# The helped tile's prefetch: the fetch schedule, the scratch views it uses, the index loads and the choice of the matmul operand

A Trainium2 kernel in raw Bass, reviewed for correctness before it was run.

## The reference

~~~python
import numpy as np
import jax
import jax.numpy as jnp
def _softmax(x, axis=-1):
    return jax.nn.softmax(x, axis=axis)
def _gelu(x):
    return jax.nn.gelu(x, approximate=True)
def _silu(x):
    return jax.nn.silu(x)
def _sigmoid(x):
    return jax.nn.sigmoid(x)
def _layernorm(x, axis=-1, eps=1e-05):
    m = jnp.mean(x, axis=axis, keepdims=True)
    v = jnp.var(x, axis=axis, keepdims=True)
    return (x - m) / jnp.sqrt(v + eps)
def _scatter_add(tgt, idx, src, axis=0):
    return tgt.at[idx].add(src)
def _segment_sum(src, seg, n):
    return jax.ops.segment_sum(src, seg, n)
kernel_name = 'mk_gnn_resnorm_d1_gnn_r8_3a8f78'
def setup_inputs(seed: int=0):
    np.random.seed(seed)
    _w = jnp.asarray
    def _rec_inputs():
        import jax
        import jax.numpy as jnp
        _gk = jax.random.key(seed)
        x = -8.776e-05 + 1 * jax.random.normal(jax.random.fold_in(_gk, 1), (6250, 256), jnp.float32)
        _s = jax.random.randint(jax.random.fold_in(_gk, 2), (100000,), 0, 6250, jnp.int32)
        _d = jax.random.randint(jax.random.fold_in(_gk, 3), (100000,), 0, 6250, jnp.int32)
        _loop = jnp.arange(6250, dtype=jnp.int32)
        src = jnp.concatenate([_s, _d, _loop])
        dst = jnp.concatenate([_d, _s, _loop])
        _o = jnp.argsort(dst, stable=True)
        src = src[_o]
        dst = dst[_o]
        edge_type_16 = jax.random.randint(jax.random.fold_in(_gk, 12), (206250,), 0, 16, jnp.int32)
        edge_weight1 = jax.random.uniform(jax.random.fold_in(_gk, 13), (206250, 1), jnp.float32, 0.0, 0.999998)
        return (x, src, dst, edge_type_16, edge_weight1)
    x, src, dst, edge_type_16, edge_weight1 = _rec_inputs()
    def _L0_gnn_setup():
        import jax, jax.numpy as jnp
        import numpy as np
        N_NODES = 2500
        N_EDGES = 40000
        NUM_RELS = 16
        IN_FEAT = 256
        OUT_FEAT = 256
        key = jax.random.key(seed)
        k_h, k_w, k_n, k_s, k_d, k_r = jax.random.split(key, 6)
        h = jax.random.normal(k_h, (N_NODES, IN_FEAT), dtype=jnp.float32)
        weight = jax.random.normal(k_w, (NUM_RELS, IN_FEAT, OUT_FEAT), dtype=jnp.float32)
        norm = jax.random.uniform(k_n, (N_EDGES, 1), dtype=jnp.float32)
        src = jax.random.randint(k_s, (N_EDGES,), 0, N_NODES, dtype=jnp.int32)
        dst = jax.random.randint(k_d, (N_EDGES,), 0, N_NODES, dtype=jnp.int32)
        rel_type = jax.random.randint(k_r, (N_EDGES,), 0, NUM_RELS, dtype=jnp.int32)
        return {'h': h, 'weight': weight, 'norm': norm, 'src': src, 'dst': dst, 'rel_type': rel_type}
    _L0_gnn_all = _L0_gnn_setup()
    _L0_gnn_in = {k: v for k, v in _L0_gnn_all.items() if k in ('weight',)}
    del _L0_gnn_all
    return {'x': x, 'src': src, 'dst': dst, 'edge_type_16': edge_type_16, 'edge_weight1': edge_weight1, 'L0_gnn_weight': _L0_gnn_in['weight']}
def reference(x, src, dst, edge_type_16, edge_weight1, L0_gnn_weight):
    import jax
    import jax.numpy as jnp
    def _L0_gnn_ref(h, weight, norm, src, dst, rel_type):
        import jax, jax.numpy as jnp
        import numpy as np
        N_NODES = 2500
        N_EDGES = 40000
        NUM_RELS = 16
        IN_FEAT = 256
        OUT_FEAT = 256
        transformed = jnp.einsum('ni,rio->rno', h, weight)
        msg = transformed[rel_type, src] * norm
        out = jax.ops.segment_sum(msg, dst, num_segments=h.shape[0])
        return out
    x = _layernorm(x + _L0_gnn_ref(x, L0_gnn_weight, edge_weight1, src, dst, edge_type_16), axis=-1)
    return x
_drawn_inputs = setup_inputs
def setup_inputs(seed=0):
    import zlib
    import numpy as np
    out = dict(_drawn_inputs(seed))
    spreads = {}
    factors = {}
    for name, (base, spread) in spreads.items():
        noise = np.random.default_rng([zlib.crc32(name.encode()), seed]).standard_normal(out[name].shape)
        drawn = base * np.exp(spread * noise) if base else spread * noise
        out[name] = jnp.asarray(drawn.astype(out[name].dtype))
    for name, factor in factors.items():
        out[name] = (out[name] * factor).astype(out[name].dtype)
    return out
~~~

## The kernel before

This version passed the check below.

Parts that the change does not touch are left out, as marked.

~~~python
from collections import namedtuple
from contextlib import ExitStack
from itertools import count
from math import ceil, sqrt
import concourse.bass as bass
from concourse import mybir
ALU = mybir.AluOpType
ACT = mybir.ActivationFunctionType
AX_X = mybir.AxisListType.X
F32 = mybir.dt.float32
F32R = mybir.dt.float32r
I32 = mybir.dt.int32
P = 128
EPS = 1e-5
SB = 128
UNIT = 1
SPREAD = 3.9
def windows(nodes, edges):
    degree = edges / nodes
    sigma = sqrt(degree)
    tiles = ceil((degree * SB + SPREAD * sigma * sqrt(SB)) / P)
    spans = []
# ... lines 23 to 42 left out
def build(nc, x, src, dst, rel, norm, weight, out):
    N, F = x.shape
    E = src.shape[0]
    R = weight.shape[0]
    KH = F // P
    NB = ceil(N / SB)
    LAST = N - (NB - 1) * SB
    WIN = windows(N, E)
    CT = len(WIN)
    CE = CT * P
    GN = 512 // R
    GROUPS = SB // GN
    OPEN = 2
    RING = 11
    PARTS = ceil(N / GN)
    PT = 10
    BT = GROUPS * PT
    PART_EDGES = PT * P
    SHARED = 6
    DEGREE = E / N
    WMAX = max(end - first for first, end in WIN) * R
    FIRST_ENDS = (4, 9, 13, 17, 22, 26, 30, 34)
    SROW = 330
    SROWS = E // SROW
    SP = 125
    SC = SROWS // SP
    PACK = 125
    BOUNDS = PARTS - GROUPS
    HALF = BOUNDS // 2
    FIRST_AT, TOTAL_AT = 16, 212
    PAD_DST = 1 << 19
    assert FIRST_ENDS[-1] == CT - 1 <= BT - 1 and GROUPS % OPEN == 0 and PARTS == GROUPS * NB
    assert SROWS * SROW == E and SP * SC == SROWS and 2 * HALF == BOUNDS <= 192 and E % PACK == 0
    plan = [[Step(t, t, first, end, [(g, max(first, g * GN), min(end, (g + 1) * GN)) for g in range(GROUPS)
                                     if first < (g + 1) * GN and end > g * GN])
             for t, (first, end) in enumerate(WIN)]]
    for b in range(1, NB):
        steps = []
        for s in range(GROUPS):
            part, base = GROUPS * b + s, GN * s
            if part > GROUPS:
                steps.append(Step(PT * s, BT + s, base - SHARED, base, [(part - 1, base - SHARED, base)]))
            for j, (first, end) in enumerate(part_windows(DEGREE, min(GN, N - GN * part), PT)):
                steps.append(Step(PT * s + j, PT * s + j, base + first, base + end,
                                  [(part, base + first, base + end)]))
        plan.append(steps)
    LAST_TILES = len([1 for step in plan[NB - 1] if step.row >= BT - PT and step.column < BT])
    length = [len(steps) for steps in plan] + [BT, BT]
    start_of = [sum(length[:b]) for b in range(NB + 3)]
    flat = [(b, step) for b in range(NB) for step in plan[b]]
    opens, closes, row_done = {}, {}, {}
    for n, (b, step) in enumerate(flat):
        row_done[b, step.row] = n
        for part, _, _ in step.parts:
            opens.setdefault(part, n)
            closes[part] = n
    ends = [n for n, (b, step) in enumerate(flat)
            if (step.row in FIRST_ENDS if b == 0 else step.column >= BT or step.row % PT == 4) or n == len(flat) - 1]
    ends_before = [sum(1 for end in ends if end < n) for n in range(len(flat))]
    EVAC_LAG = 4
    HELPED = [b for b in range(4, NB - 1) if b % 3 == 1]
    HELPED_ROW = BT - PT + 6
    AT_ONCE = 8
    FETCH = (8, 40, 16, 40, 24)
    SLOTS = 3
    CONVERT, TURN, COPY, KEYS = range(4)
    FIRST_PREPARE = (14, 15, 16, 17)
    SECOND_PREPARE = (1, 2, 4, 6)
    PREPARE = (18, 21, 26, 31)
    AHEAD = 2
    SEEK_ROW, SEEK_GATHER, SEEK_EDGE, SEEK_TURN, SEEK_TABLE, SEEK_COUNTS, SEEK_COPY = 2, 8, 10, 9, 11, 12, 13
    WEIGHTS_AT = {12 + n * 23 // R: n for n in range(R)}
    WEIGHTS_BEFORE = 2
    SURE = 8
    CONFIRM = 3
    PRODUCT_FROM = 6
    NORM_AT = 10
    ENDED_AT, TOTAL_STEP, FLAG_AT = 12, 14, 18
    def products_at(b, t):
        if b == NB - 1:
            return 2 if PRODUCT_FROM <= t < PRODUCT_FROM + KH * R // 2 else 0
        def upto(t):
            return 0 if t < PRODUCT_FROM else ceil(KH * R * (t - PRODUCT_FROM + 1) / (length[b] - PRODUCT_FROM))
        return upto(t) - upto(t - 1)
    DIRECT = 4
    ET = 125
    NT = E // ET
    NR = 125
    NN = N // NR
    assert NT * ET == E and NN * NR == N and KH * P == F and ET <= P
    acc = nc.dram_tensor("acc", [N, F], F32, kind="Internal").ap()
    packed = nc.dram_tensor("packed", [4, E + PART_EDGES], I32, kind="Internal").ap()
    norm_i = norm.rearrange("e a -> (e a)").bitcast(I32)
    with ExitStack() as ctx:
        def sb(name, shape, dt=F32):
            return ctx.enter_context(nc.sbuf_tensor(name, shape, dt))
        fast = ExitStack()
        def sbf(name, shape, dt=F32):
            return fast.enter_context(nc.sbuf_tensor(name, shape, dt))
        def sem(name):
            return ctx.enter_context(nc.semaphore(name))
        ident = sb("ident", [P, P])
        earlier = sb("earlier", [P, P])
        rel_iota = sb("rel_iota", [P, R])
        eps_col = sb("eps_col", [P, 1])
        ones = sb("ones", [P, 1])
        bound_col = sb("bound_col", [P, 2])
        sample_i = sb("sample_i", [P, SC], I32)
        sample = sb("sample", [P, SC])
        below = sb("below", [P, SC, BOUNDS])
        hit_row = sb("hit_row", [P, 2])
        hit_row_i = sb("hit_row_i", [P, 2], I32)
        hit_cnt = sb("hit_cnt", [P, 2])
        first_edge = sb("first_edge", [P, 2])
        first_i = sb("first_i", [1, BOUNDS], I32)
        tiles_row = sb("tiles_row", [1, BOUNDS])
        tiles_i = sb("tiles_i", [1, BOUNDS], I32)
        tiles_of = sb("tiles_of", [P, BOUNDS])
        ones_row = sb("ones_row", [1, P])
        pad_i = sb("pad_i", [64, 2, PART_EDGES // 64], I32)
        raw = sb("raw", [BT, 4, P], I32)
        raw_f = sb("raw_f", [BT, 3, P])
        meta = sb("meta", [P, SLOTS, 4, BT])
        idx = sb("idx", [P, SLOTS, BT], I32)
        key_a = sb("key_a", [P, BT])
        key_all = sb("key_all", [P, BT])
# ... lines 169 to 171 left out
        tile_no = sb("tile_no", [P, PT])
        hits = sb("hits", [P, 1])
        total = sb("total", [P, 1])
        first_base = sb("first_base", [P, CT])
        first_width = sb("first_width", [P, CT])
        win_base = sb("win_base", [P, BT + GROUPS])
        win_width = sb("win_width", [P, BT + GROUPS])
        block_base = sb("block_base", [P, NB + 1])
        col_iota = sb("col_iota", [P, WMAX])
        rows = sb("rows", [P, BT, F])
        spread = sb("spread", [P, RING, WMAX])
        xr = sb("xr", [P, F])
        direct_idx = sb("direct_idx", [P, DIRECT], I32)
        z_rows = sb("z_rows", [P, 3, F])
        z, z_own, z_out = (z_rows[:, n, :] for n in range(3))
        z_stat = sb("z_stat", [P, 6])
        z_mv = sb("z_mv", [P, 2])
        z_std = sb("z_std", [P, 1])
        z_rstd = sb("z_rstd", [P, 1])
        flag_f = sb("flag_f", [1, 1])
        flag_i = sb("flag_i", [1, 1], I32)
        w_raw = sb("w_raw", [P, 2, KH, F])
        w_parts = sbf("w_parts", [P, R, KH, 2, F], F32R)
        a_hi = sbf("a_hi", [P, 2, KH, R, SB], F32R)
        a_lo = sbf("a_lo", [P, 2, KH, R, SB], F32R)
        fast.close()
        w_sb = sb("w_sb", [P, R, KH, F])
        g_src = sb("g_src", [P, 1], I32)
        g_dst = sb("g_dst", [P, 1], I32)
        g_rel = sb("g_rel", [P, 1], I32)
        g_norm = sb("g_norm", [P, 1])
        g_dstf = sb("g_dstf", [P, 1])
        g_relf = sb("g_relf", [P, 1])
        g_dstw = sb("g_dstw", [P, P])
        g_rows = sb("g_rows", [P, F])
        g_cur = sb("g_cur", [P, F])
        g_msg = sb("g_msg", [P, F])
        g_msgT = sb("g_msgT", [P, KH, P])
        g_mask = sb("g_mask", [P, R])
        g_y = sb("g_y", [P, F])
        g_eq = sb("g_eq", [P, P])
        g_dup = sb("g_dup", [P, P])
        g_ndup = sb("g_ndup", [P, 1])
        g_to = sb("g_to", [P, 1])
        g_toi = sb("g_toi", [P, 1], I32)
        n_stat = sb("n_stat", [P, 6])
        n_mv = sb("n_mv", [P, 2])
        n_std = sb("n_std", [P, 1])
        n_rstd = sb("n_rstd", [P, 1])
        n_out = sb("n_out", [P, F])
        ps_a = ctx.enter_context(nc.psum_tensor("ps_a", [P, OPEN, KH, GN * R], F32))
        ps_m = ctx.enter_context(nc.psum_tensor("ps_m", [P, 512], F32))
        ps_i = ctx.enter_context(nc.psum_tensor("ps_i", [P, 512], F32))
        ps_z = ctx.enter_context(nc.psum_tensor("ps_z", [P, 2, 512], F32))
        spare = rows[:, CT:BT, :].rearrange("p t f -> p (t f)")
        hit_dst = spare[:, 0:2 * SROW].bitcast(I32).rearrange("p (q e) -> p q e", q=2)
        bound_row, first_tile, first_near = (spare[:, n:n + BOUNDS]
                                             for n in range(2 * SROW, 2 * SROW + 3 * BOUNDS, BOUNDS))
        near_rows = below[:, 0:2, :].rearrange("p c b -> p (c b)")[:, 0:F]
        near_src = below[0:1, 2, 0:P].bitcast(I32)
        hit_cmp = z_rows.rearrange("p n f -> p (n f)")[:, 0:2 * SROW].rearrange("p (q e) -> p q e", q=2)
        ps_f = ps_m[:, 256:512]
        iota = ps_i[:, 0:WMAX]
        ps_t = ps_m[:, 0:KH * P].rearrange("p (k e) -> p k e", k=KH)
        ps_d = ps_z[:, 1, 0:P]
        ps_r = ps_a[:, :, 0, :]
        ps_s = ps_z[:, 0, 0:F]
        general_weights_in = sem("general_weights_in")
        constants_made = sem("constants_made")
        acc_filled = sem("acc_filled")
        general_started = sem("general_started")
        tile_edges_in = sem("tile_edges_in")
        src_rows_in = sem("src_rows_in")
        dst_rows_in = sem("dst_rows_in")
        messages_turned = sem("messages_turned")
        messages_copied = sem("messages_copied")
        relation_multiplied = sem("relation_multiplied")
        relation_added = sem("relation_added")
        sums_made = sem("sums_made")
        rows_updated = sem("rows_updated")
        rows_stored = sem("rows_stored")
        general_steps = sem("general_steps")
        norm_rows_in = sem("norm_rows_in")
        norm_deviation_made = sem("norm_deviation_made")
        norm_variance_made = sem("norm_variance_made")
        norm_rows_made = sem("norm_rows_made")
        norm_rows_stored = sem("norm_rows_stored")
        tile_ended = sem("tile_ended")
        ticks = sem("ticks")
        samples_in = sem("samples_in")
        edges_packed = sem("edges_packed")
        padding_made = sem("padding_made")
        samples_compared = sem("samples_compared")
        samples_counted = sem("samples_counted")
        hit_row_made = sem("hit_row_made")
        hit_row_in = sem("hit_row_in")
        first_edge_made = sem("first_edge_made")
        first_edge_turned = sem("first_edge_turned")
        first_edges_ready = sem("first_edges_ready")
        tile_counts_made = sem("tile_counts_made")
        tile_counts_ready = sem("tile_counts_ready")
        tile_counts_spread = sem("tile_counts_spread")
        tile_counts_copied = sem("tile_counts_copied")
        edges_in = sem("edges_in")
        direct_idx_in = sem("direct_idx_in")
        edges_converted = sem("edges_converted")
        edges_turned = sem("edges_turned")
        edges_copied = sem("edges_copied")
        keys_made = sem("keys_made")
        spreads_made = sem("spreads_made")
        tiles_summed = sem("tiles_summed")
        a_upper_made = sem("a_upper_made")
        products_made = sem("products_made")
        own_rows_in = sem("own_rows_in")
        residual_added = sem("residual_added")
        upper_added = sem("upper_added")
        variance_steps = sem("variance_steps")
        deviation_made = sem("deviation_made")
# ... lines 290 to 310 left out
        G = slice(0, ET)
# ... lines 312 to 317 left out
        def signals(n):
            return ends_before[n] + 1 if n >= 0 else 0
        def prepared(b, t, step):
            if b == 0:
                return [1] if t == FIRST_PREPARE[step] else []
            found = [2] if b == 1 and t == SECOND_PREPARE[step] else []
            if t == PREPARE[step] and 3 <= b + AHEAD < NB:
                found.append(b + AHEAD)
            return found
        evacuated_at = {}
        for part, n in closes.items():
            evacuated_at.setdefault(n, []).append(part)
        def columns(b):
            return CT if b == 0 else BT
        def own_tiles(b):
            return [step.row for step in plan[b] if step.column < BT and not helped(b, step.row)]
        def helped(b, row):
            return b in HELPED and row == HELPED_ROW
        def pair(row):
            return row // PT * (SURE // 2) + row % PT // 2
        def is_late(b, row):
            return row % PT >= SURE or (b == 0 and row == CT - 1)
        upto, so_far = {}, {}
        for b in range(NB):
            for row in own_tiles(b):
                if not is_late(b, row):
                    so_far[pair(row)] = so_far.get(pair(row), 0) + 16
            for row in own_tiles(b):
                upto[b, row] = so_far.get(pair(row), 0)
        def arrives(b, row):
            return late_in[row // PT] if is_late(b, row) else rows_in[pair(row)]
        def arrival(b, row):
            if is_late(b, row):
                return late_in[row // PT], 16 if row == CT - 1 else 32
            return rows_in[pair(row)], upto[b, row]
        def fast_sync(sp):
            def load_edges(b):
                for s in range(GROUPS):
                    n = GROUPS * (b - 1) + s
                    first = sp.value_load(first_i[0:1, n:n + 1], min_val=0, max_val=E)
                    sp.dma_start(raw[PT * s:PT * s + PT, :, :],
                                 packed[:, bass.ds(first, PART_EDGES)].rearrange("a (j p) -> j a p", p=P)).then_inc(
                                     edges_in, 16)
            def open_tile(b):
                if b > HELPED[0]:
                    sp.wait_ge(tiles_summed, signals(row_done[b - 3, HELPED_ROW]))
                n = GROUPS * b - 1
                first = sp.value_load(first_i[0:1, n:n + 1], min_val=0, max_val=E)
                sp.dma_start(near_src[:, :], packed[0:1, bass.ds(first + HELPED_ROW % PT * P, P)]).then_inc(
                    near_src_in, 16)
                sp.wait_ge(near_src_in, 16 * (HELPED.index(b) + 1))
            def fetch_rows(b, chunk):
                tile = next((h for h in HELPED if h - 3 <= b < h), None)
                stage = {(-3, 1): 0, (-2, 0): 1, (-2, 1): 2, (-1, 0): 3, (-1, 1): 4}.get((b - tile, chunk)) if tile else None
                if stage is None:
                    return
                if stage == 0:
                    open_tile(tile)
                for p in range(sum(FETCH[:stage]), sum(FETCH[:stage + 1]), AT_ONCE):
                    _, found = nc.values_load_multi_w_load_instructions(
                        near_src[0:1, p:p + AT_ONCE], engines=[mybir.EngineType.SP], min_val=0, max_val=N - 1)
                    for q, row in enumerate(found):
                        sp.dma_start(near_rows[p + q:p + q + 1, :], x[bass.ds(row, 1), :]).then_inc(
                            near_rows_in[HELPED.index(tile) % 2], 16)
            def raw_left(b):
                sp.wait_ge(edges_converted, b)
                sp.wait_ge(edges_turned, b)
            def load_weights(n):
                if n >= 2:
                    sp.wait_ge(w_lower_made, n - 1)
                sp.dma_start(w_raw[:, n % 2, :, :], weight[n, :, :].rearrange("(k p) n -> p k n", p=P)).then_inc(
                    weights_in[n % 2], 16)
            sp.dma_start(direct_idx[:, :], src[0:DIRECT * P].rearrange("(j p) -> p j", p=P),
                         allow_slow_non_contiguous=True).then_inc(direct_idx_in, 16)
            for a, v in enumerate((src, dst, rel, norm_i)):
                sp.dma_start(raw[0:CT, a, :], v[0:CE].rearrange("(j p) -> j p", p=P)).then_inc(edges_in, 16)
            sp.dma_start(sample_i[0:SP, :], dst.rearrange("(p c e) -> p c e", c=SC, e=SROW)[:, :, 0],
                         allow_slow_non_contiguous=True).then_inc(samples_in, 16)
            sp.dma_start(xr[:, :], x[0:SB, :]).then_inc(own_rows_in, 16)
            for n in range(WEIGHTS_BEFORE):
                load_weights(n)
            sp.wait_ge(first_edges_ready, 1)
            sp.wait_ge(edges_packed, 8 * 16)
            raw_left(1)
            load_edges(1)
            for n in range(WEIGHTS_BEFORE, R):
                load_weights(n)
            raw_left(2)
            load_edges(2)
            raw_left(3)
            load_edges(3)
            for b in range(1, NB):
                if b + 3 < NB:
                    raw_left(b + 3)
                    load_edges(b + 3)
                fetch_rows(b, 0)
                sp.wait_ge(rows_normalised, b)
                rows_of = min(SB, N - b * SB)
                sp.dma_start(out[(b - 1) * SB:b * SB, :], z_out[:, :]).then_inc(rows_out, 16)
                sp.dma_start(xr[0:rows_of, :], x[b * SB:b * SB + rows_of, :]).then_inc(own_rows_in, 16)
                fetch_rows(b, 1)
            sp.wait_ge(rows_normalised, NB)
            EVEN = LAST // 16 * 16
            sp.dma_start(out[(NB - 1) * SB:N - LAST + EVEN, :], z_out[0:EVEN, :]).then_inc(rows_out, 16)
            sp.dma_start(out[N - LAST + EVEN:N, :], z_out[EVEN:LAST, :]).then_inc(rows_out, 16)
            flag = uncounted(sp)
            sp.wait_ge(rows_out, (NB + 1) * 16)
            return flag
        def fast_pool(pool):
            pool.memset(ident[:, :], 0.0).then_inc(constants_made, 1)
            pool.iota(bound_row[:, :], [[GN, BOUNDS]], base=SB, channel_multiplier=0,
                      allow_small_or_imprecise_dtypes=True).then_inc(constants_made, 1)
            pool.iota(bound_col[:, :], [[GN * HALF, 2]], base=SB, channel_multiplier=GN,
                      allow_small_or_imprecise_dtypes=True).then_inc(constants_made, 1)
            pool.wait_ge(constants_made, 3)
            pool.affine_select(out=ident[:, :], in_=ident[:, :], compare_op=ALU.not_equal, fill=1.0,
                               base=0, pattern=[[-1, P]], channel_multiplier=1).then_inc(constants_made, 1)
            pool.iota(tile_no[:, :], [[1, PT]], base=0, channel_multiplier=0,
                      allow_small_or_imprecise_dtypes=True).then_inc(constants_made, 1)
# ... lines 437 to 442 left out
            for width, t0, t1 in runs([(step.end - step.first) * R for step in plan[0]]):
                pool.memset(first_width[:, t0:t1], float(width)).then_inc(window_widths_made, 1)
            gathered = [pool.alloc_register(f"gathered{s}") for s in range(GROUPS)]
            def gather(b, row, arrived):
                index = direct_idx[:, row:row + 1] if b == 0 and row < DIRECT else idx[:, b % SLOTS, row:row + 1]
                pool.indirect_dma_start(rows[:, row, :], None, x,
                                        bass.IndirectOffsetOnAxis(ap=index, axis=0)).then_inc(arrived, 16)
            def confirm(s):
                pool.wait_ge(late_in[s], gathered[s])
                pool.sem_inc(optional_rows_in, 1)
            def buffers_left(b, row):
# ... lines 454 to 456 left out
            def gather_first():
# ... lines 458 to 468 left out
                for s in range(GROUPS):
                    pool.reg_mov(gathered[s], 32 if PT * s + PT <= CT else 16)
            def gather_block(b):
                pool.wait_ge(keys_made, b + 1)
                for row in own_tiles(b):
# ... lines 474 to 481 left out
                    elif j == SURE:
                        tiles = pool.value_load(tiles_i[0:1, n:n + 1], min_val=-BOUNDS * P, max_val=BOUNDS * P)
                        with pool.If(tiles > SURE):
                            gather(b, row, late_in[s])
                            pool.reg_add(gathered[s], gathered[s], 16)
                            with pool.If(tiles > SURE + 1):
                                gather(b, row + 1, late_in[s])
                                pool.reg_add(gathered[s], gathered[s], 16)
            gather_first()
            pool.wait_ge(tile_counts_ready, 1)
            for b in range(1, NB):
                gather_block(b)
        def fast_vector(dve):
# ... lines 495 to 499 left out
            def seek_samples():
                dve.wait_ge(samples_in, 16)
                done(dve.tensor_copy(sample[0:SP, :], sample_i[0:SP, :]))
                for c in range(SC):
                    dve.tensor_scalar(below[0:SP, c, :], bound_row[0:SP, :], sample[0:SP, c:c + 1], None,
                                      ALU.is_gt).then_inc(samples_compared, 1)
            B = slice(0, HALF)
# ... lines 507 to 641 left out
            for base, t0, t1 in first_runs:
                dve.memset(first_base[:, t0:t1], float(base - 1)).then_inc(window_bases_made, 1)
            dve.memset(spare[:, 2 * SROW + BOUNDS:], 0.0).then_inc(window_bases_made, 1)
            dve.memset(total[:, :], 0.0).then_inc(window_bases_made, 1)
            dve.memset(ones_row[:, :], 1.0).then_inc(window_bases_made, 1)
# ... lines 647 to 660 left out
        def fast_scalar(act):
            def convert_edges(b):
                wait(act, edges_in, b, 64, 64)
                wait(act, edges_turned, b, 1, 0)
                C = columns(b)
# ... lines 666 to 715 left out
        def fast_tensor(pe):
            def seek_count():
# ... lines 718 to 720 left out
                for q in range(2):
                    for c in range(SC):
                        ins = pe.matmul(ps_f[0:HALF, q:q + 1], below[0:SP, c, q * HALF:(q + 1) * HALF],
                                        ones[0:SP, :], start=c == 0, stop=c == SC - 1)
                ins.then_inc(samples_counted, 1)
            def seek_turn():
                pe.wait_ge(first_edge_made, 1)
                for q in range(2):
                    at_q = FIRST_AT + q * HALF
                    pe.transpose(ps_f[0:1, at_q:at_q + HALF], first_edge[0:HALF, q:q + 1],
                                 ident[0:HALF, 0:HALF]).then_inc(first_edge_turned, 1)
            def seek_counts():
                pe.wait_ge(tile_counts_made, 1)
                pe.matmul(ps_f[:, FIRST_AT:FIRST_AT + BOUNDS], ones_row[0:1, :], tiles_row[0:1, :],
                          start=True, stop=True).then_inc(tile_counts_spread, 1)
            def turn_edges(b):
                wait(pe, edges_converted, b, 1, 1)
                wait(pe, edges_copied, b, 1, 0)
                if b == 1:
                    pe.wait_ge(tile_counts_copied, 1)
                C = columns(b)
                for a in range(4):
                    v = raw_f[0:C, a, :] if a < 3 else raw[0:C, a, :].bitcast(F32)
                    ins = pe.transpose(ps_m[:, a * C:(a + 1) * C], v, ident[0:C, 0:C])
                ins.then_inc(edges_turned, 1)
            def product(b, n):
                r, h = n // KH, n % KH
                if n == 0:
                    if b == 1:
                        pe.wait_ge(w_lower_made, R)
                    wait(pe, a_lower_made, b, GROUPS * KH, 0)
                    wait(pe, residual_added, b, 1, -2)
                zk, ak = ps_z[:, (b + 1) % 2, :], (b + 1) % 2
                pe.matmul(zk, a_hi[:, ak, h, r, :], w_parts[:, r, h, :, :].rearrange("p a f -> p (a f)"),
                          start=n == 0, stop=False, skip_group_check=True)
                ins = pe.matmul(zk[:, 0:F], a_lo[:, ak, h, r, :], w_parts[:, r, h, 0, :],
                                start=False, stop=n == KH * R - 1, skip_group_check=True)
                if n == KH * R - 1:
                    ins.then_inc(products_made, 1)
            def tile_block(b, sums, products, rows_):
                done, arrived = 0, set()
                for t in range(length[b]):
                    if sums:
                        n, step = start_of[b] + t, plan[b][t]
                        if b == NB - 2 and t == TOTAL_STEP:
                            pe.wait_ge(count_ended, 1)
                            pe.matmul(ps_f[0:1, TOTAL_AT:TOTAL_AT + 1], total[:, :], ones[:, :], start=True,
                                      stop=True).then_inc(flag_steps, 1)
                        for ahead in prepared(b, t, TURN):
                            turn_edges(ahead)
                        if b == 0 and t == SEEK_TURN:
                            seek_turn()
                        if b == 0 and t == SEEK_COUNTS:
                            seek_counts()
                        pe.wait_ge(spreads_made, n + 1)
                        if step.row not in arrived:
                            arrived.add(step.row)
                            if helped(b, step.row):
                                h = HELPED.index(b)
                                pe.wait_ge(near_rows_in[h % 2], 16 * P * (h // 2 + 1))
                            elif b == 0 or step.row % PT < SURE:
                                if arrival(b, step.row) not in arrived:
                                    arrived.add(arrival(b, step.row))
                                    pe.wait_ge(*arrival(b, step.row))
                            elif step.row % PT == SURE:
                                pe.wait_ge(optional_rows_in, GROUPS * (b - 1) + step.row // PT + 1)
                        for h in range(KH):
                            for part, begin, stop in step.parts:
                                if opens[part] == n and part >= OPEN:
                                    pe.wait_ge(a_lower_made, KH * (part - OPEN) + h + 1)
                            for part, begin, stop in step.parts:
                                g, zero = part % GROUPS, (part % GROUPS) * GN
                                if begin < 0:
                                    zero -= SB
                                ins = pe.matmul(
                                    ps_a[:, g % OPEN, h, (begin - zero) * R:(stop - zero) * R],
                                    (near_rows if helped(b, step.row) else rows[:, step.row, :])[:, h * P:(h + 1) * P],
                                    spread[:, n % RING, (begin - step.first) * R:(stop - step.first) * R],
                                    start=opens[part] == n, stop=False, skip_group_check=True)
                        if n in ends:
                            ins.then_inc(tiles_summed, 1)
                    if products:
                        for _ in range(products_at(b, t)):
                            product(b, done)
                            done += 1
            pe.wait_ge(constants_made, 4)
            turn_edges(0)
            seek_count()
            blocks(pe, tile_block)
        def uncounted(eng):
            eng.wait_ge(flag_steps, 3)
            return eng.value_load(flag_i[0:1, 0:1], min_val=0, max_val=1)
        def general_sync(sp):
            sp.dma_start(acc, x).then_inc(acc_filled, 16)
            sp.dma_start(w_sb[:, :, :, :], weight.rearrange("r (k p) n -> p r k n", p=P)).then_inc(
                general_weights_in, 16)
            sp.wait_ge(general_started, 1)
            sp.wait_ge(acc_filled, 16)
            with sp.Fori(0, NT) as i:
                sp.wait_ge(tile_ended, i + 1)
                sp.sem_inc(ticks, 1)
                at = bass.ds(i * ET, ET)
                sp.dma_start(g_src[G, :], src[at].rearrange("(p a) -> p a", a=1)).then_inc(tile_edges_in, 16)
                sp.dma_start(g_dst[G, :], dst[at].rearrange("(p a) -> p a", a=1)).then_inc(tile_edges_in, 16)
                sp.dma_start(g_rel[G, :], rel[at].rearrange("(p a) -> p a", a=1)).then_inc(tile_edges_in, 16)
                sp.dma_start(g_norm[G, :], norm[at, :]).then_inc(tile_edges_in, 16)
            sp.wait_ge(tile_ended, NT + 1)
            with sp.Fori(0, NN) as t:
                sp.dma_start(g_rows[0:NR, :], acc[bass.ds(t * NR, NR), :]).then_inc(norm_rows_in, 16)
                sp.wait_ge(norm_rows_made, t + 1)
                sp.sem_inc(ticks, 1)
                sp.dma_start(out[bass.ds(t * NR, NR), :], n_out[0:NR, :]).then_inc(norm_rows_stored, 16)
                sp.wait_ge(norm_rows_stored, t * 16 + 16)
                sp.sem_inc(ticks, 1)
        def general_pool(pool):
            pool.memset(earlier[:, :], 1.0).then_inc(constants_made, 1)
            pool.iota(rel_iota[:, :], [[1, R]], base=0, channel_multiplier=0,
                      allow_small_or_imprecise_dtypes=True).then_inc(constants_made, 1)
            pool.wait_ge(constants_made, 8)
            pool.affine_select(out=earlier[:, :], in_=earlier[:, :], compare_op=ALU.is_gt, fill=0.0,
                               base=0, pattern=[[-1, P]], channel_multiplier=1).then_inc(constants_made, 1)
            pool.sem_inc(tile_ended, 1)
            pool.sem_inc(general_started, 1)
            pool.wait_ge(acc_filled, 16)
            last_row = pool.to_reg(N - 1)
            with pool.Fori(0, NT) as i:
                pool.wait_ge(tile_edges_in, i * 64 + 64)
                pool.sem_inc(ticks, 1)
                pool.indirect_dma_start(g_rows[G, :], None, x, bass.IndirectOffsetOnAxis(ap=g_src[G, :], axis=0),
                                        bounds_check=last_row, oob_is_err=False).then_inc(src_rows_in, 16)
                pool.indirect_dma_start(g_cur[G, :], None, acc, bass.IndirectOffsetOnAxis(ap=g_dst[G, :], axis=0),
                                        bounds_check=last_row, oob_is_err=False).then_inc(dst_rows_in, 16)
                pool.wait_ge(rows_updated, i + 1)
                pool.sem_inc(ticks, 1)
                pool.indirect_dma_start(acc, bass.IndirectOffsetOnAxis(ap=g_toi[G, :], axis=0), g_cur[G, :], None,
# ... lines 856 to 858 left out
        def general_vector(dve):
            dve.wait_ge(constants_made, 9)
            with dve.Fori(0, NT) as i:
                c = i * 11
                def done(ins):
# ... lines 864 to 876 left out
                dve.wait_ge(general_steps, c + 7)
                done(dve.reduce_sum(g_ndup[G, :], g_dup[G, 0:ET], axis=mybir.AxisListType.X))
                dve.wait_ge(general_steps, c + 8)
                done(dve.scalar_tensor_tensor(out=g_to[G, :], in0=g_ndup[G, :], scalar=float(2 ** 16),
# ... lines 881 to 883 left out
                for r in range(R):
                    dve.wait_ge(relation_multiplied, i * R + r + 1)
                    if r == 0:
                        dve.tensor_scalar(g_y[G, :], ps_r[G, r % 2, 0:F], g_mask[G, r:r + 1], None,
                                          ALU.mult).then_inc(relation_added, 1)
                    else:
                        dve.wait_ge(relation_added, i * R + r)
                        dve.scalar_tensor_tensor(out=g_y[G, :], in0=ps_r[G, r % 2, 0:F], scalar=g_mask[G, r:r + 1],
# ... lines 892 to 897 left out
            L = slice(0, NR)
            with dve.Fori(0, NN) as t:
                dve.wait_ge(norm_rows_in, t * 16 + 16)
                c = NT * 11 + t * 4
# ... lines 902 to 914 left out
        def general_scalar(act):
            with act.Fori(0, NT) as i:
                act.wait_ge(messages_turned, i * 3 + 2)
                act.activation(g_msgT[:, :, 0:ET], ps_t[:, :, 0:ET], ACT.Copy).then_inc(messages_copied, 1)
            with act.Fori(0, NN) as t:
                act.wait_ge(norm_variance_made, t + 1)
                act.activation(n_std[0:NR, :], n_mv[0:NR, 1:2], ACT.Sqrt, bias=eps_col[0:NR, :]).then_inc(
                    norm_deviation_made, 1)
        def general_tensor(pe):
            pe.wait_ge(general_weights_in, 16)
            with pe.Fori(0, NT) as i:
                pe.wait_ge(general_steps, i * 11 + 5)
                for k in range(KH):
# ... lines 928 to 965 left out
_INS = ["x", "src", "dst", "edge_type_16", "edge_weight1", "L0_gnn_weight"]
def kernel(**inputs):
    import numpy as np
    import concourse.bacc as bacc
    from concourse.bass_utils import run_bass_kernel_spmd
    nc = bacc.Bacc("TRN2", target_bir_lowering=False, num_devices=1)
    arrays, args = {}, []
    for name in _INS:
        a = np.ascontiguousarray(inputs[name])
        arrays[f"in_{name}"] = a
        args.append(nc.dram_tensor(f"in_{name}", a.shape, mybir.dt.from_np(a.dtype), kind="ExternalInput").ap())
    out = nc.dram_tensor("out", inputs["x"].shape, F32, kind="ExternalOutput").ap()
# ... lines 978 to 980 left out
~~~

## The change

In every third block, SP fetches one tile of source rows itself with 128 single-row DMAs, which relieves the Pool gathers. The change evens out the five fetch stages. It names the dead `below` scratch once and takes `near_rows` and `near_src` from that flat view. It drops the runtime bounds check on the loaded node numbers, giving a reason, and picks the matmul's stationary operand once per step.

~~~diff
--- before.py
+++ after.py
@@ -102,9 +102,9 @@
     EVAC_LAG = 4
     HELPED = [b for b in range(4, NB - 1) if b % 3 == 1]
     HELPED_ROW = BT - PT + 6
     AT_ONCE = 8
-    FETCH = (8, 40, 16, 40, 24)
+    FETCH = (16, 32, 24, 32, 24)
     SLOTS = 3
     CONVERT, TURN, COPY, KEYS = range(4)
     FIRST_PREPARE = (14, 15, 16, 17)
     SECOND_PREPARE = (1, 2, 4, 6)
@@ -226,10 +226,11 @@
         spare = rows[:, CT:BT, :].rearrange("p t f -> p (t f)")
         hit_dst = spare[:, 0:2 * SROW].bitcast(I32).rearrange("p (q e) -> p q e", q=2)
         bound_row, first_tile, first_near = (spare[:, n:n + BOUNDS]
                                              for n in range(2 * SROW, 2 * SROW + 3 * BOUNDS, BOUNDS))
-        near_rows = below[:, 0:2, :].rearrange("p c b -> p (c b)")[:, 0:F]
-        near_src = below[0:1, 2, 0:P].bitcast(I32)
+        spare = below[:, :, :].rearrange("p c b -> p (c b)")
+        near_rows, near_src = spare[:, 0:F], spare[0:1, 2 * F:2 * F + P].bitcast(I32)
+        NODE = "an edge's source is a node's number, as the row gathers take it too"
         hit_cmp = z_rows.rearrange("p n f -> p (n f)")[:, 0:2 * SROW].rearrange("p (q e) -> p q e", q=2)
         ps_f = ps_m[:, 256:512]
         iota = ps_i[:, 0:WMAX]
         ps_t = ps_m[:, 0:KH * P].rearrange("p (k e) -> p k e", k=KH)
@@ -374,9 +375,10 @@
                 if stage == 0:
                     open_tile(tile)
                 for p in range(sum(FETCH[:stage]), sum(FETCH[:stage + 1]), AT_ONCE):
                     _, found = nc.values_load_multi_w_load_instructions(
-                        near_src[0:1, p:p + AT_ONCE], engines=[mybir.EngineType.SP], min_val=0, max_val=N - 1)
+                        near_src[0:1, p:p + AT_ONCE], engines=[mybir.EngineType.SP], min_val=0, max_val=N - 1,
+                        skip_runtime_bounds_check_because=NODE)
                     for q, row in enumerate(found):
                         sp.dma_start(near_rows[p + q:p + q + 1, :], x[bass.ds(row, 1), :]).then_inc(
                             near_rows_in[HELPED.index(tile) % 2], 16)
             def raw_left(b):
@@ -783,8 +785,11 @@
                                     arrived.add(arrival(b, step.row))
                                     pe.wait_ge(*arrival(b, step.row))
                             elif step.row % PT == SURE:
                                 pe.wait_ge(optional_rows_in, GROUPS * (b - 1) + step.row // PT + 1)
+                        gathered = rows[:, step.row, :]
+                        if helped(b, step.row):
+                            gathered = near_rows
                         for h in range(KH):
                             for part, begin, stop in step.parts:
                                 if opens[part] == n and part >= OPEN:
                                     pe.wait_ge(a_lower_made, KH * (part - OPEN) + h + 1)
@@ -793,9 +798,9 @@
                                 if begin < 0:
                                     zero -= SB
                                 ins = pe.matmul(
                                     ps_a[:, g % OPEN, h, (begin - zero) * R:(stop - zero) * R],
-                                    (near_rows if helped(b, step.row) else rows[:, step.row, :])[:, h * P:(h + 1) * P],
+                                    gathered[:, h * P:(h + 1) * P],
                                     spread[:, n % RING, (begin - step.first) * R:(stop - step.first) * R],
                                     start=opens[part] == n, stop=False, skip_group_check=True)
                         if n in ends:
                             ins.then_inc(tiles_summed, 1)
~~~

## The check

The check is the build for the chip, then a run in the instruction-level simulator with its race detector on. The run must end, and the outputs must be finite and agree with the reference within bounds. The ways it can end:

A. it passes
B. a data race: two accesses to the same memory (SBUF, PSUM or DRAM) that nothing orders, a PSUM bank conflict among them
C. a semaphore race: a wait that different increments can meet, or an increment or clear that is not ordered with a wait and can change what the wait sees
D. deadlock or hang: instructions wait on each other for ever, whether the build finds the cycle, the simulator stops, or the run times out
E. NaN or inf turns up in an output or on the way
F. wrong values: finite, but they differ from the reference by more than the check allows
G. a read of memory that was never written or still holds another tile's data, or an access out of bounds
H. the build refuses the kernel: no space, an operand or instruction that the hardware rules do not allow, or a check of the builder such as low-precision accumulation
I. the chip stops the program with an error

## The review, before the run

Sizes: N=6250, R=16, GN=32, PARTS=196, BOUNDS=192, SC=5, CT=35, BT=40. `below` holds 960 floats per partition. The old `spare`, `rows[:, 35:40, :]`, holds 1280.

**Least trusted: the name `spare`.** `build` now binds it twice. `hit_dst`, `bound_row`, `first_tile` and `first_near` are sliced before the second binding and still lie in `rows`. `fast_vector`, however, is a closure that runs later and uses the name itself: `dve.memset(spare[:, 2 * SROW + BOUNDS:], 0.0)`. It sees the last binding.

- Before, the memset cleared columns 852..1279 of `rows[:, 35:40]`. That is row 38 from column 84 on and all of row 39. `bound_row` fills row 38 below column 84.
- After, it clears columns 852..959 of `below`, which is `below[:, 4, 84:192]`. The slice is not empty, so nothing complains at build.

**Who else writes rows 38 and 39?**
- Block 0 has only 35 columns. The initial `gathered` count of 16 for group 3, against 32 for the others, agrees that these rows are not gathered there.
- From block 1 on, `gather_block` fetches row 38 only under `pool.If(tiles > SURE)` and row 39 only under `tiles > SURE + 1`.
- A part has about 32·33 = 1056 edges, or 8.25 tiles. Row 39 needs more than 1152 edges, about three sigma out, so block 1 almost surely skips it.
- `first_tile` and `first_near` may cover some of columns 852..1235. Columns 1236..1279, which are `rows[:, 39, 212:256]`, have no other visible writer.

**Who reads them?** `optional_rows_in` only confirms that the decision was made and that any gather it issued has landed. `spread` should be zero for this tile, but 0 × NaN is NaN. The memset was what made the skipped tile harmless.

With never-written SBUF filled with NaN, the h=1 accumulation in `ps_a` becomes NaN on output partitions 84..127. This passes through `a_hi`/`a_lo`, spreads over all 256 output features in `product`, and survives the layernorm. The affected nodes of block 1 are in part 7 (224..255), within the windows of those steps.

**The stray memset on `below`.** `seek_samples` writes `below[0:SP, 4, :]` on the same engine, and PE reads it after `samples_compared`. If the memsets come first, as the text suggests, the comparison overwrites the zeros. The `done(...)` in between probably waits as well. If the order were the other way round, the memset would race with `seek_count`. The calling lines are not shown, so some risk of B remains.

**Checked and found safe**
- `FETCH`: 16+32+24+32+24 = 128, and every stage is a multiple of `AT_ONCE`. `near_rows_in` still gets 128·16 per helped tile, matching `16 * P * (h // 2 + 1)`.
- `near_rows` is still columns 0..255 of `below`. `near_src` moves from 384..511 to 512..639. The two are disjoint, and both are clear of 852..959.
- Reuse of `near_rows`: `open_tile` still waits on `tiles_summed` for the helped row three blocks earlier before any new fetch. The first fetch comes after `rows_normalised` reaches 1, long after PE has read `below`.
- `gathered` in `tile_block` is a PE-side local. The register list of that name is local to `fast_pool`, so they do not clash. The operand is the same as before.
- Skipping the bounds check is sound for valid `src` values, which lie in 0..6249. Whether the builder accepts `skip_runtime_bounds_check_because` cannot be seen here, which leaves a small chance of H.
- PSUM start flags, `window_bases_made` counts and the fetch-stage waits are unchanged.
- If the left-out seek code relied on zeros in `first_tile` or `first_near`, that would be a second fault of the same kind.

The root is an uninitialised read. Since such memory is NaN rather than refused, it should show first as NaN in the block 1 sums and then in the output.

Chances: A 6%, B 10%, C 1%, D 2%, E 52%, F 3%, G 20%, H 5%, I 1%.

Forecast: E.

## The result

The version read memory that it had not written, or went out of bounds.

~~~text
RuntimeError: Attempt to read data for sbuf tensor rows (id: 43) accessed memory that's partially uninitialized
~~~

## The repair

A later version passed the same check. Against the failing version:

~~~diff
--- before.py
+++ after.py
@@ -221,20 +221,20 @@
         n_out = sb("n_out", [P, F])
         ps_a = ctx.enter_context(nc.psum_tensor("ps_a", [P, OPEN, KH, GN * R], F32))
         ps_m = ctx.enter_context(nc.psum_tensor("ps_m", [P, 512], F32))
         ps_i = ctx.enter_context(nc.psum_tensor("ps_i", [P, 512], F32))
         ps_z = ctx.enter_context(nc.psum_tensor("ps_z", [P, 2, 512], F32))
         spare = rows[:, CT:BT, :].rearrange("p t f -> p (t f)")
         hit_dst = spare[:, 0:2 * SROW].bitcast(I32).rearrange("p (q e) -> p q e", q=2)
         bound_row, first_tile, first_near = (spare[:, n:n + BOUNDS]
                                              for n in range(2 * SROW, 2 * SROW + 3 * BOUNDS, BOUNDS))
-        spare = below[:, :, :].rearrange("p c b -> p (c b)")
-        near_rows, near_src = spare[:, 0:F], spare[0:1, 2 * F:2 * F + P].bitcast(I32)
+        unused = below[:, :, :].rearrange("p c b -> p (c b)")
+        near_rows, near_src = unused[:, 0:F], unused[0:1, 2 * F:2 * F + P].bitcast(I32)
         NODE = "an edge's source is a node's number, as the row gathers take it too"
         hit_cmp = z_rows.rearrange("p n f -> p (n f)")[:, 0:2 * SROW].rearrange("p (q e) -> p q e", q=2)
         ps_f = ps_m[:, 256:512]
         iota = ps_i[:, 0:WMAX]
         ps_t = ps_m[:, 0:KH * P].rearrange("p (k e) -> p k e", k=KH)
         ps_d = ps_z[:, 1, 0:P]
         ps_r = ps_a[:, :, 0, :]
         ps_s = ps_z[:, 0, 0:F]
         general_weights_in = sem("general_weights_in")
~~~

## Why

**The fault.** The change binds a name a second time that a nested function uses later. `build` first sets `spare = rows[:, CT:BT, :].rearrange("p t f -> p (t f)")`. The change then adds `spare = below[:, :, :].rearrange("p c b -> p (c b)")`.

The views sliced between the two lines (`hit_dst`, `bound_row`, `first_tile`, `first_near`) keep pointing into `rows`. `fast_vector` is a closure, defined and run after both lines, so it takes the last binding. In it stands `dve.memset(spare[:, 2 * SROW + BOUNDS:], 0.0)`.

**The arithmetic.** `2 * SROW + BOUNDS` is 660 + 192 = 852.

- Before, the view was 5 × 256 = 1280 columns wide. The memset cleared columns 852 to 1279: `rows[:, 38, 84:256]` and all of row 39.
- After, the view is 5 × 192 = 960 columns wide. The memset clears columns 852 to 959, which is `below[:, 4, 84:192]`. The slice is legal and not empty, and the `.then_inc(window_bases_made, 1)` still fires, so neither the build nor any wait notices.

These 428 columns of `rows` have thereby lost their initial clear. Block 0 has `CT` = 35 columns, so it does not gather rows 38 and 39. From block 1 on, Pool fetches them only under `pool.If(tiles > SURE)` and `pool.If(tiles > SURE + 1)`. Except for the helped step, PE multiplies `rows[:, step.row, :]` for every planned step, whether or not the tile was fetched.

Columns 1236 to 1279, which are `rows[:, 39, 212:256]`, lie beyond `first_near`; apart from that memset their one writer in the printed code is the conditional gather of row 39. If Pool skips that gather in block 1, PE reads bytes there that nobody wrote. The tool reports just that kind of read of `rows`: "accessed memory that's partially uninitialized".

**The repair.** It changes one name: the flat view of `below` becomes `unused`, and `near_rows` and `near_src` are sliced from it. `spare` in `fast_vector` means the `rows` view again, so the memset clears the old 428 columns. This is a cure. The missing write is restored and no check is relaxed.

The rest of the change stays and passed in the later version: `FETCH = (16, 32, 24, 32, 24)`, `skip_runtime_bounds_check_because=NODE`, the `gathered` operand in `tile_block`, and the move of `near_src` to columns 512 to 639 of `below`. None of these was at fault.

**Not settled.**

- The message gives the tensor but no instruction, column or block. The PE read of row 39 in block 1 fits. A read of `first_tile` or `first_near` in the left-out seek code, if it relied on the cleared zeros, would also fit, and so would a part with too few edges to fetch row 38. All have the same lost memset behind them.
- The stray memset also writes `below[:, 4, 84:192]`, which `seek_samples` fills and PE reads. Whether that did harm is not run, since the run ended at the read.

## On a chip

Nothing shown measures this on a chip. By the code, PE would multiply whatever bytes lay in those columns by a `spread` tile that should be zero: finite leftovers would vanish, while a NaN or infinity bit pattern would spoil the sums of that part, so the result would depend on old SBUF contents. The misplaced clear of `below` could also corrupt the edge search if it came after the samples were compared; the lines that would show the order are left out.

## The review in hindsight

The review named the cause and chose the wrong letter. It singled out `spare` as bound twice and followed the closure in `fast_vector`. It computed that column 852 means `rows[:, 38, 84:]` before and `below[:, 4, 84:192]` after, and found the 44 columns with no other writer. The deciding step was to ask who else writes rows 38 and 39, and to find nothing unconditional that writes the last 44 columns of row 39.

The slip is the last inference: "Since such memory is NaN rather than refused, it should show first as NaN in the block 1 sums". This assumed that the simulator lets the read through and reports only what follows from it. The tool stopped at the read itself. The review's own sentence "The root is an uninitialised read" is what letter G describes. In order of events the operand read comes before any product, so G should have had at least the larger share, not 20% against 52%.

Its list of safe items holds: the fetch counts, the `near_rows` reuse, the `gathered` name and the bounds-check argument all survived into the passing version.

## What to carry to other kernels

When a change binds an existing name again in a builder function, search every nested function for that name: a closure takes the binding in force when it runs, while views sliced earlier keep the old one. A memset through a scratch view may be the only initial write of a buffer whose later fills are conditional, so ask for each conditional gather what the consumer reads when it is skipped. A clear that lands on the wrong tensor can still build and still raise its semaphore, so matching counts do not show that the right bytes were written. If the root is a read of unwritten memory, expect the simulator may stop at that read, before any NaN shows.
